# Loading the last routed expert's weights in pieces from within the scalar engine's MoE slots, with two alternating completion semaphores

A Trainium2 kernel in raw Bass, reviewed for correctness before it was run.

## The reference

~~~python
import numpy as np
import jax
import jax.numpy as jnp
def _softmax(x, axis=-1):
    return jax.nn.softmax(x, axis=axis)
def _gelu(x):
    return jax.nn.gelu(x, approximate=True)
def _silu(x):
    return jax.nn.silu(x)
def _sigmoid(x):
    return jax.nn.sigmoid(x)
def _layernorm(x, axis=-1, eps=1e-05):
    m = jnp.mean(x, axis=axis, keepdims=True)
    v = jnp.var(x, axis=axis, keepdims=True)
    return (x - m) / jnp.sqrt(v + eps)
def _scatter_add(tgt, idx, src, axis=0):
    return tgt.at[idx].add(src)
def _segment_sum(src, seg, n):
    return jax.ops.segment_sum(src, seg, n)
kernel_name = 'mk_early_fusion_d1_tok_img2048_r4_1f2298'
def setup_inputs(seed: int=0):
    np.random.seed(seed)
    _w = jnp.asarray
    def _rec_inputs():
        import jax
        import jax.numpy as jnp
        _rk = jax.random.key(seed)
        x = -0.00178296 + 0.498989 * jax.random.normal(jax.random.fold_in(_rk, 1), (8, 256, 64, 2), jnp.float32)
        txt = 1.28965e-05 + 0.02 * jax.random.normal(jax.random.fold_in(_rk, 2), (8, 128, 512), jnp.float32)
        return (x, txt)
    x, txt = _rec_inputs()
    def _L0_tok_setup():
        import jax, jax.numpy as jnp
        import numpy as np
        H, N, CCH, LLEN = (256, 64, 1, 512)
        key = jax.random.key(seed)
        k1, k2 = jax.random.split(key, 2)
        log_dt = jax.random.uniform(k1, (H,), jnp.float32, float(np.log(0.001)), float(np.log(0.1)))
        C = 0.5 * jax.random.normal(k2, (CCH, H, N, 2), jnp.float32)
        log_w_real = jnp.full((H, N), float(np.log(0.5)), jnp.float32)
        w_imag = jnp.broadcast_to(np.pi * jnp.arange(N, dtype=jnp.float32), (H, N)) + jnp.zeros((H, N), jnp.float32)
        return {'C': C, 'log_dt': log_dt, 'log_w_real': log_w_real, 'w_imag': w_imag, 'L': LLEN}
    _L0_tok_all = _L0_tok_setup()
    _L0_tok_in = {k: v for k, v in _L0_tok_all.items() if k in ('log_dt', 'log_w_real', 'w_imag')}
    del _L0_tok_all
    def _L0_attn_setup():
        import jax, jax.numpy as jnp
        import numpy as np
        B, T, D_MODEL = (4, 1024, 512)
        D_LATENT = 128
        D_COMP = 64
        THETA = 10000.0
        LN_EPS = 1e-05
        def _rope_tables(seq_len: int, dim: int):
            inv_freq = 1.0 / THETA ** (jnp.arange(0, dim, 2, dtype=jnp.float32) / dim)
            freqs = jnp.arange(seq_len, dtype=jnp.float32)[:, None] * inv_freq[None, :]
            cos = jnp.concatenate([jnp.cos(freqs), jnp.cos(freqs)], axis=-1)
            sin = jnp.concatenate([jnp.sin(freqs), jnp.sin(freqs)], axis=-1)
            return (cos, sin)
        def _rotate_half(x):
            x1, x2 = jnp.split(x, 2, axis=-1)
            return jnp.concatenate([-x2, x1], axis=-1)
        key = jax.random.key(seed)
        ks = jax.random.split(key, 8)
        s = 0.02
        return {'x': jax.random.normal(ks[0], (B, T, D_MODEL), dtype=jnp.float32), 'W_to_kv': jax.random.normal(ks[1], (D_LATENT, D_MODEL), dtype=jnp.float32) * s, 'W_compress': jax.random.normal(ks[2], (D_COMP, D_LATENT), dtype=jnp.float32) * s, 'ln_gamma': jnp.ones((D_COMP,), dtype=jnp.float32), 'ln_beta': jnp.zeros((D_COMP,), dtype=jnp.float32), 'W_q_comp': jax.random.normal(ks[3], (D_COMP, D_COMP), dtype=jnp.float32) * s, 'W_kv_comp': jax.random.normal(ks[4], (2 * D_COMP, D_COMP), dtype=jnp.float32) * s, 'W_comp2lat': jax.random.normal(ks[5], (D_LATENT, D_COMP), dtype=jnp.float32) * s, 'W_out_res': jnp.zeros((D_MODEL, D_LATENT), dtype=jnp.float32), 'b_out_res': jnp.zeros((D_MODEL,), dtype=jnp.float32)}
    _L0_attn_all = _L0_attn_setup()
    _L0_attn_in = {k: v for k, v in _L0_attn_all.items() if k in ('W_to_kv', 'W_compress', 'ln_gamma', 'ln_beta', 'W_q_comp', 'W_kv_comp', 'W_comp2lat', 'W_out_res', 'b_out_res')}
    del _L0_attn_all
    def _L0_ffn_setup():
        import jax, jax.numpy as jnp
        import numpy as np
        N_EXPERTS = 8
        TOP_K = 2
        N_GROUP = 4
        TOPK_GROUP = 2
        ROUTED_SCALE = 1.0
        def _group_limited_topk(scores):
            T, N = scores.shape
            E = N // N_GROUP
            group_scores = scores.reshape(T, N_GROUP, E).max(axis=-1)
            _, gidx = jax.lax.top_k(group_scores, TOPK_GROUP)
            gmask = jax.nn.one_hot(gidx, N_GROUP, dtype=scores.dtype).sum(1)
            smask = jnp.repeat(gmask, E, axis=1)
            masked = jnp.where(smask > 0, scores, jnp.zeros((), scores.dtype))
            topk_w, topk_i = jax.lax.top_k(masked, TOP_K)
            return (topk_w, topk_i)
        key = jax.random.key(seed)
        ks = jax.random.split(key, 8)
        B, S, H, F, FS, N = (2, 256, 512, 352, 704, N_EXPERTS)
        std = jnp.float32(0.02)
        return {'hidden_states': jax.random.normal(ks[0], (B, S, H), jnp.float32), 'gate_weight': jax.random.normal(ks[1], (N, H), jnp.float32) * std, 'gate_w': jax.random.normal(ks[2], (N, F, H), jnp.float32) * std, 'up_w': jax.random.normal(ks[3], (N, F, H), jnp.float32) * std, 'down_w': jax.random.normal(ks[4], (N, H, F), jnp.float32) * std, 'sh_gate_w': jax.random.normal(ks[5], (FS, H), jnp.float32) * std, 'sh_up_w': jax.random.normal(ks[6], (FS, H), jnp.float32) * std, 'sh_down_w': jax.random.normal(ks[7], (H, FS), jnp.float32) * std}
    _L0_ffn_all = _L0_ffn_setup()
    _L0_ffn_in = {k: v for k, v in _L0_ffn_all.items() if k in ('gate_weight', 'gate_w', 'up_w', 'down_w', 'sh_gate_w', 'sh_up_w', 'sh_down_w')}
    del _L0_ffn_all
    return {'x': x, 'txt': txt, 'L0_tok_log_dt': _L0_tok_in['log_dt'], 'L0_tok_log_w_real': _L0_tok_in['log_w_real'], 'L0_tok_w_imag': _L0_tok_in['w_imag'], 'L0_attn_W_to_kv': _L0_attn_in['W_to_kv'], 'L0_attn_W_compress': _L0_attn_in['W_compress'], 'L0_attn_ln_gamma': _L0_attn_in['ln_gamma'], 'L0_attn_ln_beta': _L0_attn_in['ln_beta'], 'L0_attn_W_q_comp': _L0_attn_in['W_q_comp'], 'L0_attn_W_kv_comp': _L0_attn_in['W_kv_comp'], 'L0_attn_W_comp2lat': _L0_attn_in['W_comp2lat'], 'L0_attn_W_out_res': _L0_attn_in['W_out_res'], 'L0_attn_b_out_res': _L0_attn_in['b_out_res'], 'L0_ffn_gate_weight': _L0_ffn_in['gate_weight'], 'L0_ffn_gate_w': _L0_ffn_in['gate_w'], 'L0_ffn_up_w': _L0_ffn_in['up_w'], 'L0_ffn_down_w': _L0_ffn_in['down_w'], 'L0_ffn_sh_gate_w': _L0_ffn_in['sh_gate_w'], 'L0_ffn_sh_up_w': _L0_ffn_in['sh_up_w'], 'L0_ffn_sh_down_w': _L0_ffn_in['sh_down_w']}
def reference(x, txt, L0_tok_log_dt, L0_tok_log_w_real, L0_tok_w_imag, L0_attn_W_to_kv, L0_attn_W_compress, L0_attn_ln_gamma, L0_attn_ln_beta, L0_attn_W_q_comp, L0_attn_W_kv_comp, L0_attn_W_comp2lat, L0_attn_W_out_res, L0_attn_b_out_res, L0_ffn_gate_weight, L0_ffn_gate_w, L0_ffn_up_w, L0_ffn_down_w, L0_ffn_sh_gate_w, L0_ffn_sh_up_w, L0_ffn_sh_down_w):
    import jax
    import jax.numpy as jnp
    def _L0_tok_ref(C, log_dt, log_w_real, w_imag, L):
        import jax, jax.numpy as jnp
        import numpy as np
        H, N, CCH, LLEN = (256, 64, 1, 512)
        dt = jnp.exp(log_dt)
        Cc = C[..., 0] + 1j * C[..., 1]
        w = -jnp.exp(log_w_real) + 1j * w_imag
        dtA = w * dt[:, None]
        K = dtA[:, :, None] * jnp.arange(L)
        Cm = Cc * (jnp.exp(dtA) - 1.0) / w
        K = jnp.einsum('chn,hnl->chl', Cm, jnp.exp(K))
        return 2 * K.real
    def _L0_attn_ref(x, W_to_kv, W_compress, ln_gamma, ln_beta, W_q_comp, W_kv_comp, W_comp2lat, W_out_res, b_out_res):
        import jax, jax.numpy as jnp
        import numpy as np
        B, T, D_MODEL = (4, 1024, 512)
        D_LATENT = 128
        D_COMP = 64
        THETA = 10000.0
        LN_EPS = 1e-05
        def _rope_tables(seq_len: int, dim: int):
            inv_freq = 1.0 / THETA ** (jnp.arange(0, dim, 2, dtype=jnp.float32) / dim)
            freqs = jnp.arange(seq_len, dtype=jnp.float32)[:, None] * inv_freq[None, :]
            cos = jnp.concatenate([jnp.cos(freqs), jnp.cos(freqs)], axis=-1)
            sin = jnp.concatenate([jnp.sin(freqs), jnp.sin(freqs)], axis=-1)
            return (cos, sin)
        def _rotate_half(x):
            x1, x2 = jnp.split(x, 2, axis=-1)
            return jnp.concatenate([-x2, x1], axis=-1)
        Bx, Tx, _ = x.shape
        dc = W_compress.shape[0]
        kv_latent = x @ W_to_kv.T
        c = kv_latent @ W_compress.T
        mu = jnp.mean(c, axis=-1, keepdims=True)
        var = jnp.mean((c - mu) ** 2, axis=-1, keepdims=True)
        ch = (c - mu) * jax.lax.rsqrt(var + LN_EPS) * ln_gamma + ln_beta
        q = ch @ W_q_comp.T
        kv = ch @ W_kv_comp.T
        k, v = jnp.split(kv, 2, axis=-1)
        cos, sin = _rope_tables(Tx, dc)
        q = q * cos + _rotate_half(q) * sin
        k = k * cos + _rotate_half(k) * sin
        scale = 1.0 / jnp.sqrt(jnp.float32(dc))
        scores = jnp.einsum('btd,bsd->bts', q, k) * scale
        causal = jnp.tril(jnp.ones((Tx, Tx), dtype=bool))
        scores = jnp.where(causal[None], scores, jnp.float32(-1e+30))
        attn = jax.nn.softmax(scores, axis=-1)
        o = jnp.einsum('bts,bsd->btd', attn, v)
        z = o @ W_comp2lat.T
        out = z @ W_to_kv + z @ W_out_res.T + b_out_res
        return out
    def _L0_ffn_ref(hidden_states, gate_weight, gate_w, up_w, down_w, sh_gate_w, sh_up_w, sh_down_w):
        import jax, jax.numpy as jnp
        import numpy as np
        N_EXPERTS = 8
        TOP_K = 2
        N_GROUP = 4
        TOPK_GROUP = 2
        ROUTED_SCALE = 1.0
        def _group_limited_topk(scores):
            T, N = scores.shape
            E = N // N_GROUP
            group_scores = scores.reshape(T, N_GROUP, E).max(axis=-1)
            _, gidx = jax.lax.top_k(group_scores, TOPK_GROUP)
            gmask = jax.nn.one_hot(gidx, N_GROUP, dtype=scores.dtype).sum(1)
            smask = jnp.repeat(gmask, E, axis=1)
            masked = jnp.where(smask > 0, scores, jnp.zeros((), scores.dtype))
            topk_w, topk_i = jax.lax.top_k(masked, TOP_K)
            return (topk_w, topk_i)
        B, S, H = hidden_states.shape
        h = hidden_states.reshape(-1, H)
        logits = h.astype(jnp.float32) @ gate_weight.astype(jnp.float32).T
        scores = jax.nn.softmax(logits, axis=-1)
        topk_w, topk_i = _group_limited_topk(scores)
        topk_w = (topk_w * ROUTED_SCALE).astype(h.dtype)
        wmat = (jax.nn.one_hot(topk_i, N_EXPERTS, dtype=topk_w.dtype) * topk_w[..., None]).sum(axis=1)
        g = jnp.einsum('th,nfh->ntf', h, gate_w)
        u = jnp.einsum('th,nfh->ntf', h, up_w)
        e = jnp.einsum('ntf,nhf->nth', jax.nn.silu(g) * u, down_w)
        routed = jnp.einsum('nth,tn->th', e, wmat)
        sg = h @ sh_gate_w.T
        su = h @ sh_up_w.T
        shared = jax.nn.silu(sg) * su @ sh_down_w.T
        return (routed + shared).reshape(B, S, H)
    h = _L0_tok_ref(x, L0_tok_log_dt, L0_tok_log_w_real, L0_tok_w_imag, 512)
    h = jnp.concatenate([h, txt], axis=1)
    h = h + _L0_attn_ref(_layernorm(h, axis=-1), L0_attn_W_to_kv, L0_attn_W_compress, L0_attn_ln_gamma, L0_attn_ln_beta, L0_attn_W_q_comp, L0_attn_W_kv_comp, L0_attn_W_comp2lat, L0_attn_W_out_res, L0_attn_b_out_res)
    h = h + _L0_ffn_ref(_layernorm(h, axis=-1), L0_ffn_gate_weight, L0_ffn_gate_w, L0_ffn_up_w, L0_ffn_down_w, L0_ffn_sh_gate_w, L0_ffn_sh_up_w, L0_ffn_sh_down_w)
    return h
_drawn_inputs = setup_inputs
def setup_inputs(seed=0):
    import zlib
    import numpy as np
    out = dict(_drawn_inputs(seed))
    spreads = {'L0_tok_log_w_real': (-0.6931471824645996, 0.2),
     'L0_attn_ln_gamma': (1.0, 0.6),
     'L0_attn_ln_beta': (0.0, 0.1),
     'L0_attn_W_out_res': (0.0, 0.1),
     'L0_attn_b_out_res': (0.0, 0.1)}
    factors = {'L0_attn_W_q_comp': 8.0}
    for name, (base, spread) in spreads.items():
        noise = np.random.default_rng([zlib.crc32(name.encode()), seed]).standard_normal(out[name].shape)
        drawn = base * np.exp(spread * noise) if base else spread * noise
        out[name] = jnp.asarray(drawn.astype(out[name].dtype))
    for name, factor in factors.items():
        out[name] = (out[name] * factor).astype(out[name].dtype)
    return out
~~~

## The kernel before

This version passed the check below.

Parts that the change does not touch are left out, as marked.

~~~python
from contextlib import ExitStack
import concourse.bass as bass
import numpy as np
from concourse import mybir
F32 = mybir.dt.float32
I32 = mybir.dt.int32
U32 = mybir.dt.uint32
F16 = mybir.dt.float16
BF16 = mybir.dt.bfloat16
ALU = mybir.AluOpType
ACT = mybir.ActivationFunctionType
AX = mybir.AxisListType
P = 128
B, H, N, D = 8, 256, 64, 512
TXT = 128
S = H + TXT
TB = S // P
NT = B * TB
ROWS = B * S
DC = 64
E, EG = 8, 4
F = 352
KC = D // P
FCH = [0, P, F - P]
BLK = 2 * KC * F + len(FCH) * D
NSH = 2
NB = NSH + E
SLOT_TILES = (2 * ROWS + E * (P - 1)) // P
HALF = N
PW, AW = 64, 8
HC = 32
NCHUNK = H // HC
LN_EPS = 1e-5
SCALE = DC**-0.5
MAGIC = 1.5 * 2.0**23
TWO_PI = 2 * np.pi
NEG = -1.0e30
WORK = 8784
WRITES_FROM = 82
X_SCALE = 2.0**11
W_SCALE = 2.0**8
TOP = 2.0**15
TINY = 2.0**-60
BOUND_MIN = 2.0**-100
PIECES = 8
PIECE = BLK // PIECES
MCH = 11
GCH, UCH = 6, 5
SHARED_PIECES = MCH + GCH
SP_COLS = 512
SH_UNITS = MCH + 3
UNITS = [(b, u) for b in range(B) for u in range(SH_UNITS)]
for b in range(1, B):
    UNITS[SH_UNITS * b - 3:SH_UNITS * b + 1] = [(b, 0)] + [(b - 1, u) for u in range(MCH, SH_UNITS)]
GATE_UNITS, UP_UNITS, HALF_M = (0, 2, 4, 5, 7, 9), (1, 3, 4, 6, 8, 10), 2
SHARED_BLOCK = 2
LAST_BLOCK = SHARED_BLOCK + 1
NINE_FROM = 3
# ... lines 59 to 83 left out
EARLY, NEARLY = columns([("phase", 1), ("half_pi", 1), ("half_pi_low", 1), ("centre_kv", 1), ("centre_c", 1)])
ROPE, NROPE = columns([("cos", S), ("sin", S), ("mask", P)])
LATE, NLATE = columns([
    ("ident", P), ("before", P), ("ones", P), ("rank_g", EG), ("rank_e", E), ("one_e", E), ("slot_tile", SLOT_TILES), ("others", SLOT_TILES), ("token", NT), ("scan", E * NT), ("minus_half", NT), ("w_scale", 1),
])
PAR, NPAR = columns([
# ... lines 90 to 92 left out
SIN_PI = 3.1415925
LIM = 0.5 - 2e-7
# ... lines 95 to 118 left out
def late_table():
    p = np.arange(P)[:, None]
    return fill(LATE, NLATE, {
# ... lines 122 to 124 left out
        "scan": np.tile(np.arange(NT) > 0, E), "minus_half": -0.5, "w_scale": W_SCALE,
# ... lines 126 to 130 left out
def build(nc, a):
    with ExitStack() as ctx:
        def sb(name, shape, dt=F32):
            return ctx.enter_context(nc.sbuf_tensor(name, shape, dt))
        def sem(name):
            return ctx.enter_context(nc.semaphore(name))
        def steps(name, names, looped=False):
            return Steps(sem(name), names, looped)
        big = sb("big", [P, NB * BLK])
        work = sb("work", [P, WORK])
        early = sb("early", [P, NEARLY])
        late = sb("late", [P, NLATE])
        gate_T = sb("gate_T", [P, KC * E])
        PS = ctx.enter_context(nc.psum_tensor("PS", [P, 8, 512], F32))
# ... lines 145 to 155 left out
        ident = lc("ident")
        XT1_AT = NB * BLK - 3 * D
        HT0 = XT1_AT - NT * D
        htok = cut(big, HT0, NT, D)
        Q = H * AW
        Y = cut(big, 0, B * AW, P)
        G3 = 3 * Q
        COS, U, V = cut(big, 4 * Q, G3), cut(big, 7 * Q, Q), cut(big, 8 * Q, Q)
        R2 = 9 * Q + NPAR + NROPE
        SIN = cut(big, R2, G3)
        ZR, WR, B1 = (COS[:, k * Q:(k + 1) * Q] for k in range(3))
        ZI, WI_, B2 = (SIN[:, k * Q:(k + 1) * Q] for k in range(3))
        P2, G1, G2 = ([cut(big, R2 + (3 + 2 * k + u) * Q, Q) for u in range(2)] for k in range(3))
        TURN, KT = cut(big, R2 + 3 * Q, G3), cut(big, R2 + 6 * Q, G3)
        MAG_B, CR, CI = cut(big, 0, Q), cut(big, 3 * Q, Q), cut(big, R2 + 9 * Q, Q)
        MAG_ZW = PS.rearrange("p b x -> p (b x)")
        assert R2 + 10 * Q <= NB * BLK
        SA = [cut(work, k * H, H) for k in range(16)]
        P1 = [cut(work, 16 * H + u * Q, Q) for u in range(2)]
# ... lines 175 to 178 left out
        PAR0 = 9 * Q
        par, rope = cut(big, PAR0, NPAR), cut(big, PAR0 + NPAR, NROPE)
        WB = cut(big, NB * BLK - AW * DC, AW, DC)
        TXT_T0 = cut(big, XT1_AT, AW, P)
        assert XT1_AT + AW * P <= NB * BLK - AW * DC and HT0 + 22 * D >= R2 + 9 * Q
        def pc(name):
            return par[:, PAR[name][0]:PAR[name][1]]
# ... lines 186 to 193 left out
        GROUPS = range(3)
# ... lines 195 to 206 left out
        CHUNKS = range(NCHUNK)
# ... lines 208 to 215 left out
        XX, XK, XF, XTH = (cut(work, k * H, 2 * H) for k in (0, 4, 6, 8))
        BASE, RHOB = cut(work, 12 * H, 3 * H), cut(work, 16 * H, 3 * H)
# ... lines 218 to 220 left out
        AL, BE = SH, CH
# ... lines 222 to 524 left out
        PAIRS = B // 2
        W6 = range(6)
        OUT_ORDER, OUT_BANK = (0, 3, 1, 4, 2, 5), {0: 0, 3: 1, 1: 2, 4: 3, 2: 0, 5: 1}
        SHARED0 = SHARED_BLOCK * BLK
        area = [SHARED0 + NSH * BLK]
        def alloc(*dims, dt=F32):
            at = area[0]
            area[0] += int(np.prod(dims))
            assert area[0] <= PAR0 or at >= R2 and area[0] <= HT0
            return cut(big, at, *dims)
        CH_T, QR = alloc(S), alloc(S)
        area[0] = R2
        CN = alloc(PAIRS, 3, 2 * DC)
        KROT, TQ, TK, VS, OT = alloc(S), alloc(S), alloc(S), alloc(3, P), alloc(S)
        CSQ = alloc(2 * 6, DC)
        WO = alloc(D)
        PR = [alloc(6 * P) for _ in range(2)]
        PT2 = alloc(2, 6 * P)
        PT = [PT2[:, bt, :] for bt in range(2)]
        area[0] = R2
        RX = [cut(big, k * D, D) for k in range(3)]
        XS = [cut(big, (3 + k) * D, D).bitcast(F16) for k in range(3)]
        P_AT = [0, P, 3 * P]
        T_AT = [0, 3 * P, 5 * P]
        WEIGHTS16 = big[:].bitcast(F16)
        st_at = [0]
        def small(*dims):
# ... lines 552 to 554 left out
        ST, MV, RS, VT, CVAR, CRS = small(NT, 6), small(NT, 2), small(NT), small(NT), small(NT), small(NT)
        NMAX, NMS, SUM, RSUM = small(2, 3), small(2, 3), small(2, 3), small(2, 3)
        NORM, NB_MAX, KSC, OSC = small(MCH), small(6), small(1), small(1)
        LOG = small(NT, E)
# ... lines 559 to 561 left out
        GS, GT, GSEL = small(NT, EG), small(NT, EG), small(NT, EG)
        LANDED = GS.rearrange("p t g -> p (t g)")[:, 0:SLOT_TILES].bitcast(I32)
        M01, TMAX = small(2, NT), small(NT)
        M0, M1 = M01[:, 0, :], M01[:, 1, :]
        TOT, INCL = small(E, NT), small(E, NT)
        NTILE, TINCL, BASE = small(E), small(E), small(E)
        SL, SLT, PAY = small(2, NT), small(2, NT), small(2 * NT, 2)
        IDX = SLT.bitcast(U32)
        ident16 = small(P // 2).bitcast(F16)
        EXPT, EOFF = small(SLOT_TILES), small(SLOT_TILES).bitcast(I32)
        SLOTS = small(SLOT_TILES, 2)
        G_NUM = [small(2).bitcast(U32) for _ in range(4)]
        S_NUM = [small(2).bitcast(U32) for _ in range(2)]
        GATE16 = small(KC * E).bitcast(F16)
        AMX, ARC = small(2), small(2)
        st_at[0] += -st_at[0] % 8
        STAGE0 = small(PIECE)
        x_at = st_at[0]
        small(2 * D)
        ro_at = st_at[0]
        AC = [small(F).bitcast(F16) for _ in range(2)]
        XT = [small(D) for _ in range(2)]
        SG = [small(F) for _ in range(2)]
        AT = [small(3 * P).bitcast(F16) for _ in range(2)]
        YO = [small(D) for _ in range(2)]
        assert st_at[0] <= WORK
        EXPC = cut(work, sc_at, SLOT_TILES, E)
        X = [cut(big, HT0 + slot_of(0, 2) * D + u * D, D) for u in range(4)]
        XT = [XT[0], cut(work, x_at, D), cut(big, XT1_AT + 2 * D, D), XT[1]]
# ... lines 591 to 594 left out
        XT_SH = [x_turned(work, ro_at), x_turned(big, XT1_AT)]
        look_at = R2 + D + -(R2 + D) % 8
        XT_LOOK = [x_turned(big, look_at + u * 3 * D) for u in range(2)]
        assert (SHARED_BLOCK + 3) * BLK <= look_at and look_at + 6 * D <= (SHARED_BLOCK + 4) * BLK
        A_HIGH, A_LOW = (cut(work, ro_at + 3 * D + k * GCH * S // 2, GCH * S // 2).bitcast(F16).rearrange("p (m x) -> p m x", m=GCH) for k in range(2))
        SG_SH = [cut(work, ro_at + 3 * D + GCH * S, S), cut(work, x_at + PIECE, S)]
        assert ro_at + 3 * D + GCH * S + S <= st_at[0] and PIECE + S <= 2 * D
        TXT_T1 = cut(work, ro_at, 3, AW, P)
        STAGE = [STAGE0, cut(work, x_at, PIECE)]
        STAGE_SHARED = STAGE + [cut(work, ro_at + 3 * AW * P + k * PIECE, PIECE) for k in range(2)]
        STAGE_LATE = STAGE + [cut(big, BLK - (2 - k) * PIECE, PIECE) for k in range(2)] + [cut(work, ro_at + k * PIECE, PIECE) for k in range(2)]
        STAGE_LATE.append(cut(big, HT0 + slot_of(0, 2) * D, PIECE))
        assert 3 * AW * P + 2 * PIECE <= 3 * D + GCH * S + S and 6 * D + 2 * PIECE <= BLK and PIECES == 8 and 2 * PIECE <= 3 * D
        def stage_of(k):
            return STAGE[k][:, 0:SP_COLS]
# ... lines 610 to 619 left out
        SPREAD = ["d", "d2", "ve", "vo", "eps"]
        LN_PAIRS = ((0, 1), (1, 2), (2, PAIRS))
# ... lines 622 to 634 left out
        MOMENTS = ["mv0", "mv1", "mv2", "m_eps"]
# ... lines 636 to 642 left out
        C_BANK = (0, 4, 4, 6)
# ... lines 644 to 766 left out
        LATE_PIECES = [(block, k) for block in (1, 6, 4, 5, 7) for k in range(PIECES)]
        LATE_PIECES += [(8, k) for k in range(3)] + [(0, k) for k in range(PIECES)] + [(8, k) for k in range(3, PIECES)]
        LAST_FROM = LATE_PIECES.index((0, 0))
        SPLITS = SHARED_PIECES + len(LATE_PIECES)
        LATE_COUNT = [0] * (B * SH_UNITS)
        for n in range(43, B * SH_UNITS):
            u = UNITS[n][1]
            if n < 86:
                count_here = 0 if u in UP_UNITS else 2 if u >= MCH else 1
                LATE_COUNT[n] = min(count_here, LATE_PIECES.index((8, 0)) - PIECES - sum(LATE_COUNT))
            elif n < 94:
                LATE_COUNT[n] = int(n in (88, 90, 92))
            else:
                count_here = 2 if n in (97, 98) else int(n < 97 or u in (2, 4, 5, 7, 9, MCH))
                LATE_COUNT[n] = min(count_here, len(LATE_PIECES) - PIECES - sum(LATE_COUNT))
        assert sum(LATE_COUNT) == len(LATE_PIECES) - PIECES
        def late_of(n):
            first = SHARED_PIECES + PIECES + sum(LATE_COUNT[:n])
            return range(first, first + LATE_COUNT[n])
        FIRST_OF = {block: SHARED_PIECES + LATE_PIECES.index((block, 0)) for block in (0, 1, 4, 5, 6, 7, 8)}
# ... lines 787 to 790 left out
        def piece_in(q):
            if q < SHARED_PIECES:
                return a["shared"][:, q * SP_COLS:(q + 1) * SP_COLS]
            block, k = piece_of(q)
            return a["weights"][expert_of(block)][:, k * PIECE:(k + 1) * PIECE]
        def piece_out(q, part):
            if q < SHARED_PIECES:
                at = 2 * SHARED0 + (part * SHARED_PIECES + q) * SP_COLS
                return WEIGHTS16[:, at:at + SP_COLS]
            block, k = piece_of(q)
            at = (2 * block + part) * BLK + k * PIECE
            return WEIGHTS16[:, at:at + PIECE]
        def place(q):
            if q < SHARED_PIECES:
                return q % 4 if q < MCH else q % 2
            k = q - SHARED_PIECES
            if k < PIECES:
                return (2, 3, 1, 0)[k % 4]
            return (2, 3, 6, 1, 0)[(k - PIECES) % 5] if k < LAST_FROM else (0, 1, 4, 5)[(k - LAST_FROM) % 4]
        def low_done(eng, q):
            eng.wait_ge(sp_low, q + 1)
        PLACES = [place(q) for q in range(SPLITS)]
        AHEAD = tuple(range(5, SHARED_PIECES)) + tuple(range(SHARED_PIECES + 4, SPLITS))
# ... lines 814 to 929 left out
        LATE_FROM, LATE_TO = 46, 106
        BANKS = [bank_of(n) for n in range(B * SH_UNITS)]
# ... lines 932 to 954 left out
        def ffn_tensor(pe, n0, n1):
            for n in range(n0, n1):
# ... lines 957 to 963 left out
                if u < MCH:
                    for c in range(KC):
                        at = 2 * SHARED0 + (u * KC + c) * P
                        high, low = (WEIGHTS16[:, at + part * NSH * BLK:at + part * NSH * BLK + P] for part in range(2))
                        mm = passes(pe, PS[:, bank, 0:S].rearrange("p (t x) -> p t x", t=3), high, low,
                                    XT_SH[b % 2][:, :, c, :], XT_SH[b % 2][:, :, KC + c, :], c == 0, c == KC - 1)
                else:
                    t = u - MCH
                    for m in range(GCH):
# ... lines 973 to 976 left out
                        a_high, a_low = (x[:, m, t * P:(t + 1) * P] for x in (A_HIGH, A_LOW))
                        at = 2 * SHARED0 + MCH * SP_COLS + m * D
                        d_high, d_low = (WEIGHTS16[:, at + part * NSH * BLK:at + part * NSH * BLK + D] for part in range(2))
                        if m == HALF_M:
                            pe.matmul(PS[:, bank, :], a_high, d_high, start=False, stop=False)
# ... lines 982 to 1035 left out
        LOGIT_ORDER = (0, 1, 2, 3, 4, 6, 5, 7)
# ... lines 1037 to 1040 left out
        BANK = {(0, 2): (0, 0), (0, 0): (0, 3 * P), (1, 2): (1, 0), (1, 0): (1, 3 * P), (0, 1): (2, 0), (1, 1): (3, 0)}
# ... lines 1042 to 1079 left out
        PAIR_BLOCKS = [(sb, tb) for sb in range(3) for tb in range(sb, 3)]
# ... lines 1081 to 1767 left out
            own()
            nc.vector.tensor_tensor(INCL, INCL, TOT, ALU.subtract).then_inc(did("excl"), 1)
            own()
            nc.vector.tensor_tensor(INCL, INCL, BASE.unsqueeze(2).broadcast_to([P, E, NT]), ALU.add).then_inc(did("exclb"), 1)
            own()
            nc.vector.tensor_tensor(SC, MS, INCL.rearrange("p e t -> p t e"),
                            ALU.add).then_inc(did("slot"), 1)
            for k, sel in enumerate((SEL0, SEL1)):
                own()
                nc.vector.tensor_tensor(TMP, SC, sel, ALU.mult).then_inc(did(f"p{k}"), 1)
                own()
                nc.vector.tensor_reduce(SL[:, k, :], TMP, AX.X, ALU.add).then_inc(did(f"r{k}"), 1)
        def route_table():
            own()
            nc.vector.tensor_scalar(SLT, SL, 1.0 / P, 1.0 / (2 * P) - 0.5, ALU.mult, ALU.add).then_inc(did("t"), 1)
            own()
            nc.vector.tensor_scalar(SLT, SLT, MAGIC, None, ALU.add).then_inc(did("t2"), 1)
            own()
            nc.vector.tensor_scalar(SLT, SLT, MAGIC, None, ALU.subtract).then_inc(did("t3"), 1)
            own()
            nc.vector.tensor_scalar(SL, SL, float(SLOT_TILES), None, ALU.mult).then_inc(did("i56"), 1)
            own()
            nc.vector.scalar_tensor_tensor(IDX, SLT, 1.0 - P * SLOT_TILES, SL, ALU.mult, ALU.add).then_inc(did("idx"), 1)
            for k in range(2):
                nc.vector.tensor_copy(PAY[:, k * NT:(k + 1) * NT, 0].bitcast(U32), lc("token")).then_inc(did(f"tok{k}"), 1)
            for k, m in enumerate((M0, M1)):
                own()
                nc.vector.tensor_copy(PAY[:, k * NT:(k + 1) * NT, 1], m).then_inc(did(f"w{k}"), 1)
        def route_offsets():
            own()
            nc.vector.tensor_tensor(EXPC[0:1], lc("slot_tile")[0:1].unsqueeze(2).broadcast_to([1, SLOT_TILES, E]),
                            TINCL[0:1].unsqueeze(1).broadcast_to([1, SLOT_TILES, E]), ALU.is_ge).then_inc(did("cmp"), 1)
            own()
            nc.vector.tensor_reduce(EXPT[0:1], EXPC[0:1], AX.X, ALU.add).then_inc(did("exp"), 1)
            own()
            nc.vector.tensor_scalar(EXPT[0:1], EXPT[0:1], float(E - 1), None, ALU.min).then_inc(did("expc"), 1)
            own()
            past, last, same = EXPC[0:1, :, 0], EXPC[0:1, :, 1], EXPC[0:1, 1:, 2]
            nc.vector.tensor_tensor(same, EXPT[0:1, 1:], EXPT[0:1, 0:SLOT_TILES - 1], ALU.is_equal).then_inc(did("same"), 1)
            own()
            nc.vector.scalar_tensor_tensor(LANDED[0:1, 1:], same, -16.0, lc("others")[0:1, 1:], ALU.mult, ALU.add).then_inc(did("landed"), 1)
            nc.vector.tensor_scalar(past, EXPT[0:1], float(SHARED_BLOCK), float(NSH), ALU.is_ge, ALU.mult).then_inc(did("exp2"), 1)
            nc.vector.tensor_scalar(last, EXPT[0:1], float(E - 1), float(LAST_BLOCK - E + 1 - NSH), ALU.is_ge, ALU.mult).then_inc(did("exp7"), 1)
            own()
            nc.vector.tensor_tensor(EXPT[0:1], EXPT[0:1], past, ALU.add).then_inc(did("block"), 1)
            own()
            nc.vector.tensor_tensor(EXPT[0:1], EXPT[0:1], last, ALU.add).then_inc(did("block7"), 1)
            own()
            nc.vector.tensor_scalar(EOFF[0:1], EXPT[0:1], float(2 * BLK), None, ALU.mult).then_inc(did("eoff"), 1)
        def count(pe):
            pe.wait_ge(ro_v.sem, ro_v.at("sel"))
            sel = SEL.rearrange("p t e -> p (t e)")
            pe.matmul(PS[:, 7, 0:NT * E], lc("before"), sel, start=True, stop=True)
            pe.matmul(PS[:, 7, NT * E:2 * NT * E], lc("ones"), sel, start=True, stop=True).then_inc(ro_p.now("count"), 1)
        class Moe:
            def __init__(self, name, tiles, nb, per, head):
                self.tiles, self.nb, self.units = tiles, nb, tiles * nb
                self.per, self.head = per, head
                self.tt = per // nb
                self.turns = (self.units - head) // per
                assert head + self.turns * per + 1 == self.units and self.tt % 2 == 0
                (self.gate, self.up, self.down, self.aturn, self.silu, self.acopy, self.mul,
                 self.top, self.top2, self.inv, self.high, self.low, self.y) = (sem(f"{name}_{k}") for k in (
                     "gate", "up", "down", "aturn", "silu", "acopy", "mul",
                     "top", "top2", "inv", "high", "low", "y"))
            def run(self, eng, slot, between=None):
                for c in range(self.head):
                    slot(0, c)
                    if between is not None:
                        between(c)
                with eng.Fori(0, self.turns) as i:
                    for c in range(self.head, self.head + self.per):
                        slot(i, c)
                slot(self.turns, self.head)
            def unit(self, i, c):
                return i * self.per + c
            def tile(self, i, t):
                return i * self.tt + t
            def from_(self, i, c, n):
                return not isinstance(i, int) or c >= n
        routed = Moe("ro", SLOT_TILES, 1, 4, 11 + (SLOT_TILES - 4) % 4)
        s_x, s_xr = [sem(f"s_x{u}") for u in range(4)], [sem(f"s_xr{u}") for u in range(4)]
        s_nine, nine_high, nine_low = sem("s_nine"), sem("nine_high"), sem("nine_low")
        s_gi, s_si, s_go = (sem(n) for n in ("s_gi", "s_si", "s_go"))
        s_add = [sem(f"s_add{u}") for u in range(2)]
        GB, UB, TBK, OB = (1, 2), (3, 4), 5, (6, 7)
        big16 = big[:].bitcast(F16)
        def moe_tensor(pe, m, offset, x_sem, between=None):
            nb = m.nb
            def passes(out, x_high, x_low, w_high, w_low, start, stop):
                pe.matmul(out, x_high, w_high, start=start, stop=False)
                pe.matmul(out, x_high, w_low, start=False, stop=False)
                return pe.matmul(out, x_low, w_high, start=False, stop=stop)
            def product(i, c, k, wo):
                bank, done = ((GB[c % 2], m.gate), (UB[c % 2], m.up))[k]
                x = XT16[c % 4]
                for ch in range(KC):
                    at = (k * KC + ch) * F
                    mm = passes(PS[:, bank, 0:F], x[:, ch * P:(ch + 1) * P], x[:, (KC + ch) * P:(KC + ch + 1) * P],
                                wo(at, F, P), wo(BLK + at, F, P), ch == 0, ch == KC - 1)
                mm.then_inc(done, 1)
            def turn_a(i, c):
                u = c % 2
                pe.wait_ge(m.low, m.unit(i, c + 1))
                if m.from_(i, c, 1):
                    pe.wait_ge(m.acopy, m.unit(i, c))
                for part in range(2):
                    for j, at in enumerate(FCH):
                        to = (part * len(FCH) + j) * P
                        mm = pe.transpose(PS[:, TBK, :].bitcast(F16)[:, to:to + P], AC[u][:, part * F + at:part * F + at + P], ident16)
                mm.then_inc(m.aturn, 1)
            def down(i, c):
                u = c % 2
                wo = offset(pe, i, c)
                pe.wait_ge(m.acopy, m.unit(i, c + 1))
                if m.from_(i, c, 2):
                    pe.wait_ge(m.y, m.unit(i, c - 1))
                for j in range(len(FCH)):
                    at = 2 * KC * F + j * D
                    high, low = (AT[u][:, (part * len(FCH) + j) * P:(part * len(FCH) + j + 1) * P] for part in range(2))
                    mm = passes(PS[:, OB[u], :], high, low, wo(at, D, P), wo(BLK + at, D, P), j == 0, j == len(FCH) - 1)
                mm.then_inc(m.down, 1)
            def slot(i, c):
                wo = offset(pe, i, c)
                pe.wait_ge(x_sem[c % 4], (i + c // 4 + 1) * 16)
                if m.from_(i, c, 2):
                    pe.wait_ge(m.silu, m.unit(i, c - 1))
                    pe.wait_ge(m.mul, m.unit(i, c - 1))
                product(i, c, 0, wo)
                if m.from_(i, c, 2):
                    down(i, c - 2)
                product(i, c, 1, wo)
                if m.from_(i, c, 1):
                    turn_a(i, c - 1)
            m.run(pe, slot, between)
            down(m.turns, m.head - 1)
            turn_a(m.turns, m.head)
            down(m.turns, m.head)
        def moe_scalar(act, m, split=None):
            nb = m.nb
            def copy_a(i, c):
                act.wait_ge(m.aturn, m.unit(i, c + 1))
                if m.from_(i, c, 2):
                    act.wait_ge(m.down, m.unit(i, c - 1))
                act.activation(AT[c % 2], PS[:, TBK, :].bitcast(F16)[:, 0:2 * len(FCH) * P], ACT.Copy).then_inc(m.acopy, 1)
            def high(i, c):
                u = c % 2
                act.wait_ge(m.inv, m.unit(i, c + 1))
                if m.from_(i, c, 2):
                    act.wait_ge(m.aturn, m.unit(i, c - 1))
                act.activation(AC[u][:, 0:F], SG[u], ACT.Copy, scale=ARC[:, u:u + 1]).then_inc(m.high, 1)
            def slot(i, c):
                if m.from_(i, c, 2):
                    copy_a(i, c - 2)
                act.wait_ge(m.gate, m.unit(i, c + 1))
                if m.from_(i, c, 2):
                    act.wait_ge(m.low, m.unit(i, c - 1))
                act.activation(SG[c % 2], PS[:, GB[c % 2], 0:F], ACT.Silu, scale=1 / (X_SCALE * W_SCALE)).then_inc(m.silu, 1)
                if m.from_(i, c, 1):
                    high(i, c - 1)
                if split is not None and isinstance(i, int):
                    split(act, i, c)
            m.run(act, slot)
            copy_a(m.turns, m.head - 1)
            high(m.turns, m.head)
# ... lines 1933 to 1949 left out
                    dve.wait_ge(m.high, m.unit(i, c - 1))
                v.reciprocal(inv, top).then_inc(m.inv, 1)
                dve.wait_ge(m.inv, m.unit(i, c + 1))
                dve.wait_ge(m.high, m.unit(i, c + 1))
                v.scalar_tensor_tensor(AC[u][:, F:2 * F], a, inv, AC[u][:, 0:F], ALU.mult, ALU.subtract).then_inc(
                    m.low, 1)
                if m.from_(i, c, 1):
                    dve.wait_ge(m.down, m.unit(i, c))
                    result(dve, i, c - 1)
                if split is not None and isinstance(i, int):
                    split(dve, i, c)
            m.run(dve, slot, between)
            dve.wait_ge(m.down, m.unit(m.turns, m.head + 1))
            result(dve, m.turns, m.head)
        def routed_offset(pe, i, c):
            wo = pe.value_load(at_tile(EOFF[0:1], i, c), min_val=0, max_val=(NB - 2) * 2 * BLK)
            return lambda at, width, k: big16[0:k, bass.ds(wo + at, width)]
        def at_tile(x, i, t):
            return x[:, t + i * routed.tt:t + i * routed.tt + 1] if isinstance(i, int) else x[:, bass.ds(i * routed.tt + t, 1)]
        def routed_result(dve, i, t):
            u = t % 2
            if routed.from_(i, t, 2):
                dve.wait_ge(s_add[u], (i * (routed.tt // 2) + t // 2) * 16)
            nc.vector.tensor_scalar(YO[u], PS[:, OB[u], :], AMX[:, u:u + 1], at_tile(SLOTS[:, :, 1], i, t), ALU.mult,
                                    ALU.mult).then_inc(routed.y, 1)
        def routed_gpsimd(pool):
            def numbers(i, t):
                x = SLOTS.rearrange("p t c -> p (t c)").bitcast(U32)
                return x[:, 2 * t:2 * t + 2] if isinstance(i, int) else x[:, bass.ds(i * 8 + t * 2, 2)]
            def gather(i, t):
                u = t % 4
                if t >= 4:
                    pool.wait_ge(s_xr[u], (i + t // 4) * 16)
                pool.tensor_copy(G_NUM[u], numbers(i, t)).then_inc(s_gi, 1)
                pool.wait_ge(s_gi, i * 4 + (t + 1))
                pool.sem_inc(s_go, 1)
                pool.indirect_dma_start(X16[u], None, x2_d, bass.IndirectOffsetOnAxis(ap=G_NUM[u][:, 0:1], axis=0)).then_inc(
                    s_x[u], 16)
            def scatter(i, t):
                u = t % 2
                if t >= 2:
                    pool.wait_ge(s_add[u], (i * 2 + t // 2) * 16)
                pool.tensor_copy(S_NUM[u], numbers(i, t)).then_inc(s_si, 1)
                if 1 <= t < 3:
                    pool.wait_ge(s_add[1 - u], (t + 1) // 2 * 16)
                elif t >= 3:
                    at = LANDED[0:1, t:t + 1] if isinstance(i, int) else LANDED[0:1, bass.ds(i * 4 + t, 1)]
                    pool.wait_ge(s_add[1 - u], pool.value_load(at, min_val=16, max_val=16 * SLOT_TILES))
                pool.wait_ge(s_si, i * 4 + (t + 1))
                pool.wait_ge(routed.y, i * 4 + (t + 1))
                pool.sem_inc(s_go, 1)
                pool.indirect_dma_start(out_d, bass.IndirectOffsetOnAxis(ap=S_NUM[u][:, 0:1], axis=0), YO[u], None,
                                        compute_op=ALU.add).then_inc(s_add[u], 16)
            ahead = 5
            pool.wait_ge(s_slots, 16)
            pool.wait_ge(s_pad, 1)
            pool.wait_ge(ro_v.sem, ro_v.at("landed"))
            low_done(pool, SHARED_PIECES + LAST_FROM - 1)
            for u in range(3):
                pool.wait_ge(s_x2[u], B * 16)
            gather(0, 0)
            gather(0, 1)
            pool.wait_ge(ff_p, after(B - 1, MCH - 1))
            for t in range(2, ahead):
                gather(0, t)
            for b in range(B):
                pool.wait_ge(s_out[b], 3 * 16)
            for t in range(4):
                gather(0, t + ahead)
                scatter(0, t)
            turns = (SLOT_TILES - ahead - 4) // 4
            with pool.Fori(0, turns) as i:
                for t in range(4, 8):
                    gather(i, t + ahead)
                    scatter(i, t)
            for t in range(4 * turns + 4, SLOT_TILES):
                if t + ahead < SLOT_TILES:
                    gather(0, t + ahead)
                scatter(0, t)
            for u in range(2):
                pool.wait_ge(s_add[u], (SLOT_TILES + 1 - u) // 2 * 16)
        def nine_scalar(act, i, c):
            k = c - NINE_FROM
            if 0 <= k < PIECES:
                if k == 0:
                    act.wait_ge(s_nine, 16)
                at = 2 * LAST_BLOCK * BLK + k * PIECE
                act.activation(big16[:, at:at + PIECE], big[:, SHARED0 + k * PIECE:SHARED0 + (k + 1) * PIECE], ACT.Copy, scale=W_SCALE).then_inc(nine_high, 1)
        def nine_vector(dve, i, c):
            k = c - NINE_FROM
            if 0 <= k < PIECES:
                at = 2 * LAST_BLOCK * BLK + k * PIECE
                dve.wait_ge(nine_high, k + 1)
                nc.vector.scalar_tensor_tensor(big16[:, at + BLK:at + BLK + PIECE], big[:, SHARED0 + k * PIECE:SHARED0 + (k + 1) * PIECE], W_SCALE,
                                               big16[:, at:at + PIECE], ALU.mult, ALU.subtract).then_inc(nine_low, 1)
        block = ctx.enter_context(nc.Block())
        @block.sync
        def _(sp):
            tok_sync(sp)
            attn_sync(sp)
        @block.scalar
        def _(act):
            tok_scalar(act)
            attn_scalar(act)
            act.wait_ge(ff_p, B * SH_UNITS)
            act.dma_start(big[:, SHARED0:SHARED0 + BLK], a["weights"][E - 1]).then_inc(s_nine, 16)
            moe_scalar(act, routed, nine_scalar)
        @block.gpsimd
        def _(pool):
            tok_gpsimd(pool)
            attn_gpsimd(pool)
            routed_gpsimd(pool)
        @block.vector
        def _(dve):
            tok_vector(dve)
            attn_vector(dve)
            dve.wait_ge(s_slots, 16)
            moe_vector(dve, routed, routed_result, nine_vector)
        @block.tensor
        def _(pe):
            tok_tensor(pe)
            attn_tensor(pe)
            pe.wait_ge(ro_v.sem, ro_v.at("eoff"))
            low_done(pe, SPLITS - 1)
            def between(c):
                if c == 0:
                    pe.wait_ge(ff_add, NT)
                elif c == routed.head - 1:
                    pe.wait_ge(nine_low, PIECES)
            moe_tensor(pe, routed, routed_offset, s_xr, between)
def declare(nc, a):
    a["x2"] = nc.dram_tensor("x2_dram", (ROWS + 2 * P, 2 * D), F16, kind="Internal").ap()
    a["slots"] = nc.dram_tensor("slots_dram", (SLOT_TILES * P, 2), U32, kind="Internal").ap()
    a["out"] = nc.dram_tensor("out_dram", (ROWS + 2 * P, D), F32, kind="ExternalOutput").ap()
def layouts(x):
    def both(t):
        return np.concatenate([t, t], 0)
    def twice(w):
        t = np.zeros((2 * DC, 2 * DC), w.dtype)
        t[:DC, :DC] = w
        t[DC:, DC:] = w
        return t
    def chunks(w):
        return w.T.reshape(KC, P, -1).transpose(1, 0, 2)
    def block(gate, up, down):
        d = np.zeros((len(FCH) * P, D), down.dtype)
        d[:2 * P], d[5 * P - F:] = down.T[:2 * P], down.T[2 * P:]
        return np.concatenate([chunks(gate).reshape(P, -1), chunks(up).reshape(P, -1),
                               d.reshape(len(FCH), P, D).transpose(1, 0, 2).reshape(P, -1)], 1)
    def shared_block():
        gate, up, down = (x[f"L0_ffn_sh_{k}_w"] for k in ("gate", "up", "down"))
        half = np.concatenate([gate[UCH * P:], up[UCH * P:]], 0)
        order = []
        for m in range(UCH):
            if m == HALF_M:
                order.append(half)
            order += [gate[m * P:(m + 1) * P], up[m * P:(m + 1) * P]]
        both_T = np.concatenate(order, 0).T.reshape(KC, P, MCH, P).transpose(1, 2, 0, 3).reshape(P, -1)
        last = np.concatenate([down.T[UCH * P:]] * 2, 0)
        d = np.insert(down.T[:UCH * P].reshape(UCH, P, D), HALF_M, last, 0).transpose(1, 0, 2).reshape(P, -1)
        return np.concatenate([both_T, d], 1)
    wq, wk, wv = x["L0_attn_W_q_comp"], x["L0_attn_W_kv_comp"][:DC], x["L0_attn_W_kv_comp"][DC:]
    rot = (np.arange(DC) + DC // 2) % DC
    order = np.arange(H).reshape(2, NCHUNK, HC // 2).transpose(1, 0, 2).reshape(-1)
    c = x["x"][:, order].transpose(2, 1, 0, 3)
    out = {
        "dt_w": np.concatenate([np.broadcast_to(x["L0_tok_log_dt"][order], (P, H)), both(x["L0_tok_log_w_real"][order].T)], 1),
        "w_imag": both(x["L0_tok_w_imag"][order].T),
        "c_real": both(c[..., 0].reshape(N, H * B)), "c_imag": both(c[..., 1].reshape(N, H * B)),
        "txt": x["txt"].transpose(1, 0, 2),
        "txt_T": x["txt"].reshape(B // 2, 2, TXT, AW, PW).transpose(1, 4, 0, 3, 2).reshape(P, -1),
        "gate_T": chunks(x["L0_ffn_gate_weight"]).reshape(P, KC * E),
        "shared": shared_block(),
        "weights": np.stack([block(x["L0_ffn_gate_w"][n], x["L0_ffn_up_w"][n], x["L0_ffn_down_w"][n]) for n in range(E)]),
        "early": early_table(), "late": late_table(), "rope": rope_table(), "pad": pad_table(),
        "par": np.concatenate([
            x["L0_attn_W_to_kv"], x["L0_attn_W_compress"].T, x["L0_attn_W_out_res"].T,
            x["L0_attn_W_comp2lat"], x["L0_attn_W_comp2lat"],
            twice(wq.T), twice(wq[rot].T), twice(wk.T), twice(wk[rot].T), twice(wv.T),
            both(x["L0_attn_ln_gamma"][:, None]), both(x["L0_attn_ln_beta"][:, None]),
            np.broadcast_to(x["L0_attn_b_out_res"], (P, D))], 1),
    }
    return {k: np.ascontiguousarray(v) for k, v in out.items()}
def kernel(**inputs):
    from concourse import bacc
    from concourse.bass_utils import run_bass_kernel_spmd
    nc = bacc.Bacc("TRN2", target_bir_lowering=False, num_devices=1)
    given = layouts({k: np.asarray(v) for k, v in inputs.items()})
    arrays = {f"in_{k}": v for k, v in given.items()}
    a = {k: nc.dram_tensor(f"in_{k}", v.shape, mybir.dt.from_np(v.dtype), kind="ExternalInput").ap() for k, v in given.items()}
# ... lines 2140 to 2144 left out
~~~

## The change

The last expert's fp32 weight block used to arrive by one large DMA, issued after the shared FFN, and the first split piece waited for the whole block. This version cuts the load into eight pieces and issues one in each of the first eight head slots of the routed MoE on the scalar queue. Each piece is converted to its scaled high and low fp16 parts three slots after its load is issued. Two semaphores alternate between even and odd pieces, so that each conversion waits only for its own piece.

~~~diff
--- before.py
+++ after.py
@@ -1846,9 +1846,9 @@
             def from_(self, i, c, n):
                 return not isinstance(i, int) or c >= n
         routed = Moe("ro", SLOT_TILES, 1, 4, 11 + (SLOT_TILES - 4) % 4)
         s_x, s_xr = [sem(f"s_x{u}") for u in range(4)], [sem(f"s_xr{u}") for u in range(4)]
-        s_nine, nine_high, nine_low = sem("s_nine"), sem("nine_high"), sem("nine_low")
+        s_nine, nine_high, nine_low = [sem(f"s_nine{u}") for u in range(2)], sem("nine_high"), sem("nine_low")
         s_gi, s_si, s_go = (sem(n) for n in ("s_gi", "s_si", "s_go"))
         s_add = [sem(f"s_add{u}") for u in range(2)]
         GB, UB, TBK, OB = (1, 2), (3, 4), 5, (6, 7)
         big16 = big[:].bitcast(F16)
@@ -2028,12 +2028,14 @@
                 scatter(0, t)
             for u in range(2):
                 pool.wait_ge(s_add[u], (SLOT_TILES + 1 - u) // 2 * 16)
         def nine_scalar(act, i, c):
+            if c < PIECES:
+                act.dma_start(big[:, SHARED0 + c * PIECE:SHARED0 + (c + 1) * PIECE], a["weights"][E - 1][:, c * PIECE:(c + 1) * PIECE]).then_inc(
+                    s_nine[c % 2], 16)
             k = c - NINE_FROM
             if 0 <= k < PIECES:
-                if k == 0:
-                    act.wait_ge(s_nine, 16)
+                act.wait_ge(s_nine[k % 2], 16 * (k // 2 + 1))
                 at = 2 * LAST_BLOCK * BLK + k * PIECE
                 act.activation(big16[:, at:at + PIECE], big[:, SHARED0 + k * PIECE:SHARED0 + (k + 1) * PIECE], ACT.Copy, scale=W_SCALE).then_inc(nine_high, 1)
         def nine_vector(dve, i, c):
             k = c - NINE_FROM
@@ -2051,9 +2053,8 @@
         def _(act):
             tok_scalar(act)
             attn_scalar(act)
             act.wait_ge(ff_p, B * SH_UNITS)
-            act.dma_start(big[:, SHARED0:SHARED0 + BLK], a["weights"][E - 1]).then_inc(s_nine, 16)
             moe_scalar(act, routed, nine_scalar)
         @block.gpsimd
         def _(pool):
             tok_gpsimd(pool)
~~~

## The check

The check is the build for the chip, then a run in the instruction-level simulator with its race detector on. The run must end, and the outputs must be finite and agree with the reference within bounds. The ways it can end:

A. it passes
B. a data race: two accesses to the same memory (SBUF, PSUM or DRAM) that nothing orders, a PSUM bank conflict among them
C. a semaphore race: a wait that different increments can meet, or an increment or clear that is not ordered with a wait and can change what the wait sees
D. deadlock or hang: instructions wait on each other for ever, whether the build finds the cycle, the simulator stops, or the run times out
E. NaN or inf turns up in an output or on the way
F. wrong values: finite, but they differ from the reference by more than the check allows
G. a read of memory that was never written or still holds another tile's data, or an access out of bounds
H. the build refuses the kernel: no space, an operand or instruction that the hardware rules do not allow, or a check of the builder such as low-precision accumulation
I. the chip stops the program with an error

## The review, before the run

**Trip counts.** `SLOT_TILES` is 7160 // 128 = 55, `per` is 4 and `head` is 11 + 51 % 4 = 14, so `turns` is 10 and 14 + 40 + 1 = 55 holds. `split` runs only for an integer `i`, which means c = 0..13 and the final call with c = 14. Loads are issued at c = 0..7 and conversions run at c = 3..10, all in the unrolled head. The last call has k = 11 and does nothing. No load is repeated or lost.

**Totals.** Each semaphore gets four increments of 16. The waits ask for 16, 32, 48 and 64, so every threshold is reachable. The scalar engine issues load k three slots before it waits for it, so no cycle arises there. The vector engine's `dve.wait_ge(nine_high, k + 1)` and the tensor engine's `pe.wait_ge(nine_low, PIECES)` are unchanged.

**Memory before the load.** The target is block 2 of `big`, the first half of the shared weights. `act.wait_ge(ff_p, B * SH_UNITS)` still precedes all eight loads in the same instruction stream, so the earlier readers are ordered exactly as before. The pieces are disjoint: 8 × 544 = 4352 = `BLK`. No piece is overwritten later. The fp16 results go to block 3, whose reader still waits on `nine_low`.

**Layout.** The slice `a["weights"][E - 1][:, c * PIECE:(c + 1) * PIECE]` has the same form as `piece_in`. Both sides are [128, 544] fp32 with no cast, so the scalar queue may carry it. The numerics are unchanged. One more semaphore is allocated; the visible code gives no total to compare with the number available.

**Completion semaphores: the place that deserves the least trust.** The load is issued before the wait in each slot:

- c = 0: load 0 on `s_nine[0]`
- c = 1: load 1 on `s_nine[1]`
- c = 2: load 2 on `s_nine[0]`
- c = 3: load 3 on `s_nine[1]`, then wait `s_nine[0] >= 16` for piece 0

At c = 3 nothing has waited for load 0 before load 2 was issued. Both can be in flight on `s_nine[0]`, and together they can bring 32. The wait for 16 is meant for piece 0, but increments from load 2 can supply part or all of it.

The pattern persists. Load 4 is issued after the wait for piece 0, but beside load 2, which is waited for only at c = 5. In general load k+2 is issued at slot k+2, while the wait for load k stands in slot k+3. Only the last wait on each semaphore, at 64, names a unique set of increments.

The common scalar queue does not repair this. The Trainium skill's page on DMA says that completion is not FIFO per issuing engine. It adds that two in-flight DMAs on one semaphore can satisfy a wait before the earlier one has fully landed, and asks for one semaphore per in-flight slot. Four loads (k to k+3) can be outstanding at a wait, so the distance of three needs four semaphores.

The rest of the visible kernel keeps this rule. `scatter` waits `s_add[u]` for its predecessor on that semaphore before issuing. `gather` uses four `s_x` semaphores gated by `s_xr`. `s_out[b]` is waited for at its full total. The old single `s_nine` had one load and one wait.

The consequence on memory would be `act.activation` reading a piece that a DMA is still writing. A detector working on semaphores should name the ambiguous wait first. In the simulator's actual timing the values may well be right, and a detector that treats one queue as ordered would let it pass.

Chances: A 0.19, B 0.07, C 0.68, D 0.01, E 0.01, F 0.01, G 0.01, H 0.02, I 0.00.

Forecast: C.

## The result

The version failed with a semaphore race.

~~~text
SemaphoreRace: Activation (I-1355) waits for semaphore $211 s_nine0 >= 16, which can be met by Activation (I-1331) (incremented it to 16) and also by Activation (I-1344) (incremented it to 32): on hardware the wait may pass after either.
~~~

## The repair

A later version passed the same check. Against the failing version:

~~~diff
--- before.py
+++ after.py
@@ -1841,19 +1841,19 @@
                 slot(self.turns, self.head)
             def unit(self, i, c):
                 return i * self.per + c
             def tile(self, i, t):
                 return i * self.tt + t
             def from_(self, i, c, n):
                 return not isinstance(i, int) or c >= n
         routed = Moe("ro", SLOT_TILES, 1, 4, 11 + (SLOT_TILES - 4) % 4)
         s_x, s_xr = [sem(f"s_x{u}") for u in range(4)], [sem(f"s_xr{u}") for u in range(4)]
-        s_nine, nine_high, nine_low = [sem(f"s_nine{u}") for u in range(2)], sem("nine_high"), sem("nine_low")
+        s_nine, nine_high, nine_low = [sem(f"s_nine{u}") for u in range(4)], sem("nine_high"), sem("nine_low")
         s_gi, s_si, s_go = (sem(n) for n in ("s_gi", "s_si", "s_go"))
         s_add = [sem(f"s_add{u}") for u in range(2)]
         GB, UB, TBK, OB = (1, 2), (3, 4), 5, (6, 7)
         big16 = big[:].bitcast(F16)
         def moe_tensor(pe, m, offset, x_sem, between=None):
             nb = m.nb
             def passes(out, x_high, x_low, w_high, w_low, start, stop):
                 pe.matmul(out, x_high, w_high, start=start, stop=False)
                 pe.matmul(out, x_high, w_low, start=False, stop=False)
@@ -2025,22 +2025,22 @@
             for t in range(4 * turns + 4, SLOT_TILES):
                 if t + ahead < SLOT_TILES:
                     gather(0, t + ahead)
                 scatter(0, t)
             for u in range(2):
                 pool.wait_ge(s_add[u], (SLOT_TILES + 1 - u) // 2 * 16)
         def nine_scalar(act, i, c):
             if c < PIECES:
                 act.dma_start(big[:, SHARED0 + c * PIECE:SHARED0 + (c + 1) * PIECE], a["weights"][E - 1][:, c * PIECE:(c + 1) * PIECE]).then_inc(
-                    s_nine[c % 2], 16)
+                    s_nine[c % 4], 16)
             k = c - NINE_FROM
             if 0 <= k < PIECES:
-                act.wait_ge(s_nine[k % 2], 16 * (k // 2 + 1))
+                act.wait_ge(s_nine[k % 4], 16 * (k // 4 + 1))
                 at = 2 * LAST_BLOCK * BLK + k * PIECE
                 act.activation(big16[:, at:at + PIECE], big[:, SHARED0 + k * PIECE:SHARED0 + (k + 1) * PIECE], ACT.Copy, scale=W_SCALE).then_inc(nine_high, 1)
         def nine_vector(dve, i, c):
             k = c - NINE_FROM
             if 0 <= k < PIECES:
                 at = 2 * LAST_BLOCK * BLK + k * PIECE
                 dve.wait_ge(nine_high, k + 1)
                 nc.vector.scalar_tensor_tensor(big16[:, at + BLK:at + BLK + PIECE], big[:, SHARED0 + k * PIECE:SHARED0 + (k + 1) * PIECE], W_SCALE,
                                                big16[:, at:at + PIECE], ALU.mult, ALU.subtract).then_inc(nine_low, 1)
~~~

## Which parts matter

Each of these was run through the same check:

- only the part of the repair at lines 1850 to 1850 (from `s_nine, nine_high, nine_low = [sem(f"s_nine{u}") for u in range(2)], s`) of the failing version: failed with a semaphore race, as before
- only the part of the repair at lines 2034 to 2037 (from `s_nine[c % 2], 16)`) of the failing version: was refused by the build ("IndexError: list index out of range /   line 1930, in moe_scalar: m.run(act, slot) /   line 1835, in run: slot(0, c)")

## Why

**The fault.** The load of piece c is issued in slot c with `s_nine[c % 2], 16)`. The conversion of piece k runs in slot c = k + 3, since `k = c - NINE_FROM` and `NINE_FROM = 3`. Inside `nine_scalar` the `act.dma_start` stands before the `act.wait_ge`. So when the wait for piece k is reached, loads 0 to k+3 have been issued, up to load 7. Load k+2 uses the same semaphore as load k, and nothing waited for load k before load k+2 was issued.

**The message.** The threshold is `16 * (k // 2 + 1)`, and a wait on `s_nine[0]` needs an even k. Only k = 0 gives 16 there, so the reported wait `s_nine0 >= 16` is the one in slot 3. The scalar engine's order up to that point is:

- slot 0: load 0 on `s_nine[0]`
- slot 1: load 1 on `s_nine[1]`
- slot 2: load 2 on `s_nine[0]`
- slot 3: load 3 on `s_nine[1]`, then the wait `s_nine[0] >= 16`

Two loads have been issued on `s_nine[0]`, together worth 32. Those are the two increments the tool names, to 16 and to 32. The wait cannot tell piece 0's completion from piece 2's, or from a mixture of the two.

**The other waits.** By the same count:

| k | wait | issued on that semaphore |
|---|---|---|
| 0, 1 | 16 | 32 |
| 2, 3 | 32 | 48 |
| 4, 5 | 48 | 64 |
| 6, 7 | 64 | 64 |

Six of the eight waits ask for less than has been issued. Only the last wait on each semaphore is unambiguous. The tool reported the first; the other five follow from the code alone.

**The repair.** It makes four semaphores, posts load c on `s_nine[c % 4]`, and waits for `16 * (k // 4 + 1)` on `s_nine[k % 4]`. Load k+4 now follows load k on one semaphore, and it is issued in slot k+4. The wait for load k stands in slot k+3, earlier in the same instruction stream. For k = 0 to 3 each wait asks for 16 when 16 has been issued. For k = 4 to 7 it asks for 32 when 32 has been issued. Every wait therefore needs all increments issued so far on its semaphore, so this is a cure and not a silencing of the check.

**Which lines count.** The runs show that both parts are needed. The longer list alone, at line 1850, failed with a semaphore race as before, because the indices stayed modulo 2. The new indices and threshold alone were refused by the build with "IndexError: list index out of range", because the list held only two semaphores. The repair's diff holds no other changed line.

**What stays open.** The tool stopped at the semaphore race. Nothing shown says whether the failing version would have given wrong values in the simulator, or whether the detector would also have named a data race on the pieces.

## On a chip

It could do harm on a chip: the wait could pass on increments from two loads together, and `act.activation` would then convert bytes of the last expert's weights that have not landed yet. This rests on the Trainium skill's page on DMA, which says completion is not in order per issuing engine and reports stale reads on trn2 when two DMAs in flight shared one semaphore. How often the three slots of lead would hide it is not shown.

## The review in hindsight

The review named the fault and chose the right letter. The deciding step was to list the scalar engine's order slot by slot and note that "at c = 3 nothing has waited for load 0 before load 2 was issued". That put 32 issued increments against a wait for 16, which is the pair the tool reported.

Its statement that only the waits at 64 are unique agrees with the full count. Its conclusion that "the distance of three needs four semaphores" matches the repair that passed.

It also declined to treat the shared scalar queue as an ordering, and it compared the new code with `scatter`, which waits on `s_add[u]` before issuing the next transfer on that semaphore. No real flaw appears in the argument.

## What to carry to other kernels

When one DMA is split into a pipelined series, count at every wait how many increments can have been issued on that semaphore by then, by any engine; where the threshold is below that total, check which transfers can meet it. If one instruction stream issues a load ahead of the wait in each step and the wait trails by d steps, d + 1 loads can be outstanding, so a rotation over fewer than d + 1 semaphores puts two of them on one. Here d was 3: two semaphores failed and four passed. Issuing from one queue does not stand in for this, since completions on it are not ordered.
